# A change to a kernel

A Trainium2 kernel in raw Bass. Each change is traced through the code before it is run; then its result is given, and at the end why.

## The inputs

From the reference program:

~~~python
kernel_name = 'mk_dlrm_tower_d1_rec_r8_57a5f0'
~~~

The reference program's inputs, by name, type and shape:

~~~text
dense_ctx: float32 [1024, 16]
ids: int32 [1024, 16]
tbl_0: float32 [1250, 256]
tbl_1: float32 [1250, 256]
tbl_2: float32 [1250, 256]
tbl_3: float32 [12500, 256]
tbl_4: float32 [12500, 256]
tbl_5: float32 [1000, 256]
tbl_6: float32 [12500, 256]
tbl_7: float32 [1250, 256]
tbl_8: float32 [12500, 256]
tbl_9: float32 [12500, 256]
tbl_10: float32 [1250, 256]
tbl_11: float32 [1250, 256]
tbl_12: float32 [12500, 256]
tbl_13: float32 [1250, 256]
tbl_14: float32 [12500, 256]
tbl_15: float32 [1250, 256]
W_top1: float32 [64, 512]
b_top1: float32 [512]
W_top2: float32 [512, 256]
b_top2: float32 [256]
W_top3: float32 [256, 1]
L0_rec_Ws: float32 [3, 16, 256]
L0_rec_bs: float32 [3, 16]
~~~

## The kernel

This version passes the check below.

~~~python
import concourse.bass as bass
from concourse import mybir
from contextlib import ExitStack
def dlrm_tower(nc, dense_ctx, ids, tables, W_top1, b_top1, W_top2, b_top2, W_top3, layer_W, layer_b, out):
    fp32 = mybir.dt.float32
    i32 = mybir.dt.int32
    ALU = mybir.AluOpType
    ACT = mybir.ActivationFunctionType
    AX = mybir.AxisListType
    B, F = ids.shape
    L, O, E = layer_W.shape
    T = B // 128
    H = E // 128
    HB = H * 128
    D = dense_ctx.shape[1]
    C1 = W_top1.shape[1] // 128
    C2 = W_top2.shape[1] // 128
    KIN = L * O + D
    G8 = 128 // O
    NP = F // 2
    POOL_ROWS = [(0, 1, 15), (1, 2, 14), (12, 13, 3)]
    VEC_FIELDS = [14, 13, 11, 10, 9, 8, 7, 6, 5, 4, 3, 2]
    QUAD = 4
    RING_1 = 44
    RING = 44
    vec_segments = []
    at = 0
    for f in VEC_FIELDS:
        g, left = f + 1, F - 1 - f
        while left:
            n = min(left, RING_1 - at) if at < RING_1 else left
            vec_segments.append((f, g, n, at if at < RING_1 else at - RING_1, at))
            g, left, at = g + n, left - n, at + n
    VEC_PAIRS = at
    POOL_PAIRS = sum(n for _, _, n in POOL_ROWS)
    assert VEC_PAIRS + POOL_PAIRS == F * (F - 1) // 2 and VEC_PAIRS - RING_1 == RING
    NV = len(vec_segments)
    NPOOL = len(POOL_ROWS)
    VQ, PQ = VEC_PAIRS // QUAD, POOL_PAIRS // QUAD
    V0, V1, DIAG, PROJ, V2, P0, V3, P1, V4, V5 = range(10)
    USES = 10
    SETS = {V0: [("v", q) for q in range(0, 4)], V1: [("v", q) for q in range(4, 8)],
            DIAG: [("d", q) for q in range(4)], V2: [("v", q) for q in range(8, 12)],
            P0: [("p", q) for q in range(0, 4)], V3: [("v", q) for q in range(12, 16)],
            P1: [("p", q) for q in range(4, PQ)], V4: [("v", q) for q in range(16, 20)],
            V5: [("v", q) for q in range(20, VQ)]}
    ORDER = sorted(SETS)
    NS = len(ORDER)
    RELUED = 5
    SQUARES = 2
    FPS = F // SQUARES
    OPERANDS = [7, 6, 5, 4, 3, 2, 1]
    NOP = len(OPERANDS)
    def set_pairs(u):
        return QUAD * len(SETS[u]) // 4
    def operand_at(m, p):
        return (m + NOP * p) % 2
    def last_segment(f_list):
        return max(i for i, s in enumerate(vec_segments) if s[0] in f_list)
    freed_after = [last_segment([f for f in VEC_FIELDS if f // 2 == n]) + 1 for n in OPERANDS]
    def segments_before_quad(q):
        need = QUAD * (q + 1)
        return min(i for i, s in enumerate(vec_segments) if s[4] + s[2] >= need) + 1
    def pool_rows_before_quad(q):
        total = 0
        for i, (_, _, n) in enumerate(POOL_ROWS):
            total += n
            if total >= QUAD * (q + 1):
                return i + 1
    def ring_guard(seg):
        _, _, n, slot, number = seg
        first_turn = number < RING_1
        readers = []
        for u, quads in SETS.items():
            for kind, q in quads:
                if kind != "v":
                    continue
                for s in range(QUAD * q, QUAD * q + QUAD):
                    turn1 = s < RING_1
                    if turn1 != first_turn and slot <= (s if turn1 else s - RING_1) < slot + n:
                        readers.append(u)
        return (1 if first_turn else 0), max(readers) if readers else None
    CH = 4
    OC = O // CH
    def count(per_tile, t, n):
        return per_tile * (t + 2) + n
    ctx = ExitStack()
    with ctx:
        def sb(name, shape, dt=fp32):
            return ctx.enter_context(nc.sbuf_tensor(name, shape, dt))
        def ps(name, shape):
            return ctx.enter_context(nc.psum_tensor(name, shape, fp32))
        def sem(name):
            return ctx.enter_context(nc.semaphore(name))
        ids_sb = sb("ids_sb", [128, 2, F], i32)
        X = [sb(f"X{p}", [128, F, E]) for p in range(2)]
        XT = [sb(f"XT{p}", [128, F, HB]) for p in range(2)]
        vec_pairs = sb("vec_pairs", [128, RING, HB])
        pool_pairs = sb("pool_pairs", [128, POOL_PAIRS, HB])
        squares = sb("squares", [128, F, HB])
        relued = sb("relued", [128, RELUED, 512])
        partial = sb("partial", [128, 4, 128])
        proj = sb("proj", [128, 4, 128])
        cross = sb("cross", [128, O, F * F])
        mlp_in = [sb(f"mlp_in{p}", [128, KIN]) for p in range(2)]
        mlp_inT = sb("mlp_inT", [KIN, 128])
        hidden1 = sb("hidden1", [128, C1, 128])
        hidden2 = sb("hidden2", [128, C2, 128])
        tick_word = sb("tick_word", [1, 1])
        y_row = sb("y_row", [1, 2, 128])
        ident = sb("ident", [128, 128])
        pick_in_32 = sb("pick_in_32", [128, 32])
        spread32 = sb("spread32", [O, 4, 32])
        layer_rows = sb("layer_rows", [L * O, E])
        bias_in = sb("bias_in", [O, 1])
        WT = sb("WT", [128, H, 64])
        bias0 = sb("bias0", [128, 2])
        bias12 = sb("bias12", [128, 2 * O])
        w1 = sb("w1", [KIN, C1, 128])
        w2 = sb("w2", [128, C1, C2 * 128])
        w3 = sb("w3", [128, C2])
        b1 = sb("b1", [128, C1])
        b2 = sb("b2", [128, C2])
        turn_bank = ps("turn_bank", [128, 512])
        operand_bank = [ps(f"operand_bank{i}", [128, 512]) for i in range(2)]
        work_bank = [ps(f"work_bank{i}", [128, 512]) for i in range(2)]
        sum_bank = ps("sum_bank", [128, 512])
        proj_bank = ps("proj_bank", [128, 512])
        misc_bank = ps("misc_bank", [128, 512])
        z0_ps = misc_bank[:, 0:O]
        mlp_inT_ps = misc_bank[0:KIN, 128:256]
        ids_in = [sem(f"ids_in{p}") for p in range(2)]
        dense_in = [sem(f"dense_in{p}") for p in range(2)]
        y_out = [sem(f"y_out{p}") for p in range(2)]
        gathered = [sem(f"gathered{f}") for f in range(F)]
        weights_in = sem("weights_in")
        mlp_weights_in = sem("mlp_weights_in")
        tick = sem("tick")
        const_pool = sem("const_pool")
        const_vec = sem("const_vec")
        setup_vec = sem("setup_vec")
        setup_pe = sem("setup_pe")
        setup_act = sem("setup_act")
        turned = sem("turned")
        xt_ready = sem("xt_ready")
        operand_ready = sem("operand_ready")
        vec_done = sem("vec_done")
        pool_done = sem("pool_done")
        squared = sem("squared")
        work_filled = sem("work_filled")
        work_drained = sem("work_drained")
        set_summed = sem("set_summed")
        sums_copied = sem("sums_copied")
        z0_ready = sem("z0_ready")
        z0_kept = sem("z0_kept")
        proj_ready = sem("proj_ready")
        crossed = sem("crossed")
        cross_summed = sem("cross_summed")
        mlp_pe = sem("mlp_pe")
        mlp_act = sem("mlp_act")
        MA = C1 + C2 + 2
        block = ctx.enter_context(nc.Block())
        def steps(step):
            step(0, 0, 0, True, True, False)
            with nc_loop[0](0, (T - 2) // 2) as i:
                step(2 * i + 1, 1, i, True, True, True)
                step(2 * i + 2, 0, i, True, True, True)
            step(T - 1, 1, (T - 2) // 2, True, False, True)
            step(T, 0, (T - 2) // 2, False, False, True)
        nc_loop = [None]
        @block.sync
        def _(sp):
            def fetch_ids(t, p, first):
                if not first:
                    sp.wait_ge(turned, NP * (t - 1))
                sp.dma_start(ids_sb[:, p, :], ids[bass.ds(t * 128, 128), :]).then_inc(ids_in[p], 16)
            def fetch_dense(t, p, first):
                if not first:
                    sp.wait_ge(mlp_pe, count(4, t - 2, 1))
                sp.dma_start(mlp_in[p][:, L * O:KIN],
                             dense_ctx[bass.ds(t * 128, 128), :]).then_inc(dense_in[p], 16)
            def store(t, p):
                sp.wait_ge(mlp_act, count(MA, t, MA))
                sp.dma_start(out[bass.ds(t * 128, 128), :].rearrange("b o -> o b"),
                             y_row[0:1, p, :]).then_inc(y_out[p], 16)
            fetch_ids(0, 0, True)
            for p in range(2):
                sp.nop().then_inc(y_out[p], 16)
            fetch_ids(1, 1, True)
            sp.dma_start(layer_rows[:, :], layer_W.rearrange("l o e -> (l o) e")).then_inc(weights_in, 16)
            sp.dma_start(bias12[:, :], layer_b.rearrange("l o -> (l o)")[None, O:L * O]
                         .to_broadcast([128, 2 * O])).then_inc(weights_in, 16)
            with nc.allow_non_contiguous_dma(reason="16 biases, once"):
                sp.dma_start(bias_in[:, :], layer_b[0:1, :].rearrange("l o -> o l")).then_inc(weights_in, 16)
            fetch_dense(0, 0, True)
            fetch_dense(1, 1, True)
            sp.dma_start(w1[:, :, :], W_top1.rearrange("k (c n) -> k c n", n=128)).then_inc(mlp_weights_in, 16)
            sp.dma_start(w2[:, :, :], W_top2.rearrange("(c k) n -> k c n", k=128)).then_inc(mlp_weights_in, 16)
            with nc.allow_non_contiguous_dma(reason="768 biases and 256 weights, once"):
                sp.dma_start(w3[:, :], W_top3.rearrange("(c k) o -> k (c o)", k=128)).then_inc(mlp_weights_in, 16)
                sp.dma_start(b1[:, :], b_top1.rearrange("(c k) -> k c", k=128)).then_inc(mlp_weights_in, 16)
                sp.dma_start(b2[:, :], b_top2.rearrange("(c k) -> k c", k=128)).then_inc(mlp_weights_in, 16)
            with sp.Fori(0, (T - 2) // 2) as i:
                fetch_ids(2 * i + 2, 0, False)
                fetch_ids(2 * i + 3, 1, False)
                fetch_dense(2 * i + 2, 0, False)
                store(2 * i, 0)
                fetch_dense(2 * i + 3, 1, False)
                store(2 * i + 1, 1)
            store(T - 2, 0)
            store(T - 1, 1)
            for p in range(2):
                sp.wait_ge(y_out[p], 16 * (T // 2 + 1))
        @block.gpsimd
        def _(pool):
            def take_waits(n):
                pool.wait_ge(const_pool, 2)
                if not (isinstance(n, int) and n == 0):
                    pool.wait_ge(tick, n)
                pool.tensor_tensor(tick_word[:, :], ident[0:1, 0:1], ident[0:1, 0:1], ALU.mult).then_inc(tick, 1)
            def gathers(t, p, k):
                first = isinstance(k, int) and k == 0
                pool.wait_ge(ids_in[p], 16 * (k + 1))
                if not first:
                    for f in range(F):
                        pool.wait_ge(gathered[f], 16 * t)
                    pool.wait_ge(turned, NP * (t - 1))
                    pool.wait_ge(operand_ready, NOP * (t - 2) + NOP // 2 + 1)
                    take_waits(2 * (t - 2))
                elif t == 1:
                    for f in range(F):
                        pool.wait_ge(gathered[f], 16)
                for f in reversed(range(F)):
                    if f == F // 2 - 1 and not first:
                        pool.wait_ge(operand_ready, NOP * (t - 1))
                        take_waits(2 * (t - 2) + 1)
                    pool.indirect_dma_start(
                        X[p][:, f, :], None, tables[f][:, :],
                        bass.IndirectOffsetOnAxis(ap=ids_sb[:, p, f:f + 1], axis=0)).then_inc(gathered[f], 16)
            def pairs(t, p):
                at = 0
                pool.wait_ge(xt_ready, NP * (t + 1))
                if not (isinstance(t, int) and t == 0):
                    pool.wait_ge(work_filled, USES * t)
                for f, g, n in POOL_ROWS:
                    pool.tensor_tensor(pool_pairs[:, at:at + n, :],
                                       XT[p][:, f:f + 1, :].to_broadcast([128, n, HB]),
                                       XT[p][:, g:g + n, :], ALU.mult).then_inc(pool_done, 1)
                    at += n
            pool.memset(ident[:, :], 0.0).then_inc(const_pool, 1)
            gathers(0, 0, 0)
            pool.wait_ge(const_pool, 1)
            pool.affine_select(out=ident[:, :], in_=ident[:, :], compare_op=ALU.not_equal, fill=1.0,
                               base=0, pattern=[[-1, 128]], channel_multiplier=1).then_inc(const_pool, 1)
            gathers(1, 1, 0)
            pairs(0, 0)
            with pool.Fori(0, (T - 2) // 2) as i:
                gathers(2 * i + 2, 0, i + 1)
                pairs(2 * i + 1, 1)
                gathers(2 * i + 3, 1, i + 1)
                pairs(2 * i + 2, 0)
            pairs(T - 1, 1)
        @block.scalar
        def _(act):
            def turn_copy(t, p, n, first=False):
                m = NP - 1 - n
                act.wait_ge(turned, NP * t + m + 1)
                if m == 0 and not first:
                    act.wait_ge(vec_done, NV * (t - 1))
                    act.wait_ge(pool_done, NPOOL * (t - 1))
                    act.wait_ge(squared, SQUARES * (t - 1))
                    act.wait_ge(work_filled, USES * (t - 2) + PROJ + 1)
                act.activation(XT[p][:, 2 * n:2 * n + 2, :], turn_bank[:, :], ACT.Copy).then_inc(xt_ready, 1)
            def square(t, p, i, first):
                if i == 0:
                    act.wait_ge(xt_ready, NP * (t + 1))
                    if not first:
                        act.wait_ge(work_filled, USES * (t - 1) + DIAG + 1)
                act.activation(squares[:, i * FPS:(i + 1) * FPS, :], XT[p][:, i * FPS:(i + 1) * FPS, :],
                               ACT.Square).then_inc(squared, 1)
            def relu_set(t, u, first):
                s = ORDER.index(u)
                act.wait_ge(work_filled, USES * t + u + 1)
                if s >= RELUED:
                    act.wait_ge(set_summed, NS * t + s - RELUED + 1)
                elif not first:
                    act.wait_ge(set_summed, NS * t)
                cols = 128 * set_pairs(u)
                twice = u != DIAG
                act.activation(relued[:, s % RELUED, 0:cols], work_bank[u % 2][:, 0:cols], ACT.Relu,
                               bias=bias0[:, 1:2] if twice else bias0[:, 0:1],
                               scale=2.0 if twice else 1.0).then_inc(work_drained, 1)
            def copy_sums(t):
                act.wait_ge(set_summed, NS * (t + 1))
                act.activation(partial[:, :, :], sum_bank[:, :], ACT.Copy).then_inc(sums_copied, 1)
            def copy_proj(t, first):
                act.wait_ge(work_filled, USES * t + PROJ + 1)
                if not first:
                    act.wait_ge(proj_ready, t)
                act.activation(proj[:, :, :], work_bank[PROJ % 2][:, :], ACT.Copy).then_inc(work_drained, 1)
            def sum_cross(t, p, l, c):
                act.wait_ge(crossed, count(2 * CH, t, CH * l + c + 1))
                for o in range(OC * c, OC * c + OC):
                    last = act.activation(cross[:, o, :], cross[:, o, :], ACT.Relu,
                                          bias=bias12[:, O * l + o:O * l + o + 1],
                                          accum_out=mlp_in[p][:, O * (l + 1) + o:O * (l + 1) + o + 1])
                last.then_inc(cross_summed, 1)
            def mlp(t, p, k, part):
                act.wait_ge(mlp_pe, count(4, t, part + 1))
                if part == 0:
                    act.activation(mlp_inT[:, :], mlp_inT_ps, ACT.Copy).then_inc(mlp_act, 1)
                elif part == 1:
                    for c in range(C1):
                        act.activation(hidden1[:, c, :], turn_bank[:, c * 128:(c + 1) * 128], ACT.Relu,
                                       bias=b1[:, c:c + 1]).then_inc(mlp_act, 1)
                elif part == 2:
                    for c in range(C2):
                        act.activation(hidden2[:, c, :], turn_bank[:, c * 128:(c + 1) * 128], ACT.Relu,
                                       bias=b2[:, c:c + 1]).then_inc(mlp_act, 1)
                else:
                    act.wait_ge(y_out[p], 16 * (k + 1))
                    act.activation(y_row[0:1, p, :], turn_bank[0:1, 256:384], ACT.Copy).then_inc(mlp_act, 1)
            def step(t, p, k, front, fetch, back):
                first = isinstance(t, int) and t == 0
                q = 1 - p
                if back:
                    copy_sums(t - 1)
                if front:
                    square(t, p, 0, first)
                if back:
                    sum_cross(t - 1, q, 0, 0)
                    sum_cross(t - 1, q, 0, 1)
                if front:
                    relu_set(t, V0, first)
                if fetch:
                    turn_copy(t + 1, q, 7, first)
                if back:
                    sum_cross(t - 1, q, 0, 2)
                    sum_cross(t - 1, q, 0, 3)
                if fetch:
                    turn_copy(t + 1, q, 6)
                if front:
                    relu_set(t, V1, first)
                    square(t, p, 1, first)
                    relu_set(t, DIAG, first)
                    copy_proj(t, first)
                if fetch:
                    turn_copy(t + 1, q, 5)
                    turn_copy(t + 1, q, 4)
                if back:
                    sum_cross(t - 1, q, 1, 0)
                    sum_cross(t - 1, q, 1, 1)
                if front:
                    relu_set(t, V2, first)
                if fetch:
                    turn_copy(t + 1, q, 3)
                if back:
                    sum_cross(t - 1, q, 1, 2)
                if front:
                    relu_set(t, P0, first)
                if fetch:
                    turn_copy(t + 1, q, 2)
                if back:
                    sum_cross(t - 1, q, 1, 3)
                if fetch:
                    turn_copy(t + 1, q, 1)
                if front:
                    relu_set(t, V3, first)
                if fetch:
                    turn_copy(t + 1, q, 0)
                if front:
                    relu_set(t, P1, first)
                if back:
                    mlp(t - 1, q, k, 0)
                    mlp(t - 1, q, k, 1)
                if front:
                    relu_set(t, V4, first)
                if back:
                    mlp(t - 1, q, k, 2)
                if front:
                    relu_set(t, V5, first)
                if back:
                    mlp(t - 1, q, k, 3)
            act.wait_ge(setup_pe, 1)
            act.wait_ge(const_vec, 1)
            for h in range(H):
                act.activation(WT[:, h, 0:O], work_bank[0][:, 48 * h:48 * h + O], ACT.Copy).then_inc(setup_act, 1)
                act.activation(WT[:, h, 2 * O:4 * O], work_bank[0][:, 48 * h + O:48 * h + 3 * O],
                               ACT.Copy).then_inc(setup_act, 1)
            for i in range(2):
                act.activation(bias0[:, i:i + 1], work_bank[0][:, 128:129], ACT.Copy,
                               scale=1.0 + i).then_inc(setup_act, 1)
            act.wait_ge(setup_act, 6)
            act.wait_ge(mlp_weights_in, 80)
            act.nop().then_inc(cross_summed, 2 * 2 * CH)
            act.nop().then_inc(mlp_act, 2 * MA)
            for n in reversed(range(NP)):
                turn_copy(0, 0, n, True)
            nc_loop[0] = act.Fori
            steps(step)
        @block.tensor
        def _(pe):
            def turn(t, p, n, first=False):
                m = NP - 1 - n
                for f in (2 * n + 1, 2 * n):
                    pe.wait_ge(gathered[f], 16 * (t + 1))
                if not (first and m == 0):
                    pe.wait_ge(xt_ready, NP * t + m)
                if m == 0 and not first:
                    pe.wait_ge(mlp_act, count(MA, t - 3, MA))
                for i in range(2):
                    for h in range(H):
                        last = pe.transpose(turn_bank[:, 256 * i + 128 * h:256 * i + 128 * h + 128],
                                            X[p][:, 2 * n + i, 128 * h:128 * h + 128], ident[:, :])
                last.then_inc(turned, 1)
            def operand(t, p, m, first=False):
                n = OPERANDS[m]
                if m >= 2:
                    pe.wait_ge(vec_done, NV * t + freed_after[m - 2])
                elif not first:
                    pe.wait_ge(vec_done, NV * (t - 1) + freed_after[NOP - 2 + m])
                for f in (2 * n, 2 * n + 1):
                    pe.wait_ge(gathered[f], 16 * (t + 1))
                for i in range(2):
                    for h in range(H):
                        last = pe.transpose(
                            operand_bank[operand_at(m, p)][:, 256 * i + 128 * h:256 * i + 128 * h + 128],
                            X[p][:, 2 * n + i, 128 * h:128 * h + 128], ident[:, :])
                last.then_inc(operand_ready, 1)
            def wait_work_bank(t, u, first):
                if not (first and u < 2):
                    pe.wait_ge(work_drained, USES * t + u - 1)
            def contract(t, u, first):
                wait_work_bank(t, u, first)
                for kind in ("v", "p", "d"):
                    quads = [q for k, q in SETS[u] if k == kind]
                    if quads and kind == "v":
                        pe.wait_ge(vec_done, NV * t + segments_before_quad(quads[-1]))
                    elif quads and kind == "p":
                        pe.wait_ge(pool_done, NPOOL * t + pool_rows_before_quad(quads[-1]))
                    elif quads:
                        pe.wait_ge(squared, SQUARES * (t + 1))
                for h in range(H):
                    n = set_pairs(u)
                    for j in range(4):
                        kind, q = SETS[u][n * j // QUAD]
                        slot = QUAD * q + n * j % QUAD
                        if kind == "v" and slot >= RING_1:
                            slot -= RING_1
                        src = {"v": vec_pairs, "p": pool_pairs, "d": squares}[kind]
                        last = pe.matmul(work_bank[u % 2][32 * j:32 * j + 32, 0:128 * n], WT[:, h, 0:32],
                                         src[:, slot:slot + n, 128 * h:128 * h + 128],
                                         start=(h == 0), stop=(h == H - 1))
                last.then_inc(work_filled, 1)
            def add_sets(t, uses, first):
                s = ORDER.index(uses[-1])
                pe.wait_ge(work_drained, USES * t + uses[-1] + 1)
                if uses[0] == ORDER[0] and not first:
                    pe.wait_ge(sums_copied, t)
                for u in uses:
                    s = ORDER.index(u)
                    j = s % 4
                    cols = 128 * set_pairs(u)
                    pe.matmul(sum_bank[32 * j:32 * j + 32, 0:cols], pick_in_32[:, :], relued[:, s % RELUED, 0:cols],
                              start=(s < 4), stop=(s + 4 >= NS)).then_inc(set_summed, 1)
            def project(t, p, first):
                wait_work_bank(t, PROJ, first)
                for h in range(H):
                    for j in range(4):
                        last = pe.matmul(work_bank[PROJ % 2][32 * j:32 * j + 32, :], WT[:, h, 32:64],
                                         XT[p][:, 4 * j:4 * j + 4, 128 * h:128 * h + 128],
                                         start=(h == 0), stop=(h == H - 1))
                last.then_inc(work_filled, 1)
            def turn_proj(t):
                pe.wait_ge(work_drained, USES * t + PROJ + 1)
                pe.wait_ge(crossed, count(2 * CH, t - 1, 2 * CH))
                for i in range(4):
                    last = pe.transpose(proj_bank[:, 128 * i:128 * i + 128], proj[:, i, :], ident[:, :])
                last.then_inc(proj_ready, 1)
            def finish_z0(t):
                pe.wait_ge(sums_copied, t + 1)
                pe.wait_ge(z0_kept, count(1, t - 1, 1))
                for k in range(4):
                    last = pe.matmul(z0_ps, partial[:, k, :], pick_in_32[:, 0:O], start=(k == 0), stop=(k == 3))
                last.then_inc(z0_ready, 1)
            def mlp(t, p, k, part):
                if part == 0:
                    pe.wait_ge(cross_summed, count(2 * CH, t, 2 * CH))
                    pe.wait_ge(z0_kept, count(1, t, 1))
                    pe.wait_ge(dense_in[p], 16 * (k + 1))
                    pe.matmul(mlp_inT_ps, mlp_in[p][:, :], ident[:, :], start=True, stop=True).then_inc(mlp_pe, 1)
                elif part == 1:
                    pe.wait_ge(mlp_act, count(MA, t, 1))
                    pe.wait_ge(xt_ready, NP * T if isinstance(t, int) and t >= T - 2 else NP * (t + 3))
                    for c in range(C1):
                        last = pe.matmul(turn_bank[:, c * 128:(c + 1) * 128], w1[:, c, :], mlp_inT[:, :],
                                         start=True, stop=True)
                    last.then_inc(mlp_pe, 1)
                elif part == 2:
                    pe.wait_ge(mlp_act, count(MA, t, 1 + C1))
                    for m in range(C2):
                        for c in range(C1):
                            last = pe.matmul(turn_bank[:, m * 128:(m + 1) * 128], w2[:, c, m * 128:(m + 1) * 128],
                                             hidden1[:, c, :], start=(c == 0), stop=(c == C1 - 1))
                    last.then_inc(mlp_pe, 1)
                else:
                    pe.wait_ge(mlp_act, count(MA, t, 1 + C1 + C2))
                    for m in range(C2):
                        last = pe.matmul(turn_bank[0:1, 256:384], w3[:, m:m + 1], hidden2[:, m, :],
                                         start=(m == 0), stop=(m == C2 - 1))
                    last.then_inc(mlp_pe, 1)
            def step(t, p, k, front, fetch, back):
                first = isinstance(t, int) and t == 0
                q = 1 - p
                if front and not first:
                    operand(t, p, 2)
                    operand(t, p, 3)
                if back:
                    finish_z0(t - 1)
                if front:
                    if not first:
                        operand(t, p, 4)
                    contract(t, V0, first)
                if fetch:
                    turn(t + 1, q, 7)
                if front and not first:
                    operand(t, p, 5)
                if fetch:
                    turn(t + 1, q, 6)
                if front:
                    contract(t, V1, first)
                    contract(t, DIAG, first)
                    project(t, p, first)
                if fetch:
                    turn(t + 1, q, 5)
                if front:
                    operand(t, p, 6)
                if fetch:
                    turn(t + 1, q, 4)
                if front:
                    contract(t, V2, first)
                if fetch:
                    turn(t + 1, q, 3)
                if front:
                    add_sets(t, (V0, V1, DIAG, V2), first)
                    contract(t, P0, first)
                if fetch:
                    turn(t + 1, q, 2)
                if front:
                    turn_proj(t)
                if fetch:
                    turn(t + 1, q, 1)
                if front:
                    contract(t, V3, first)
                if fetch:
                    turn(t + 1, q, 0)
                    operand(t + 1, q, 0)
                if front:
                    contract(t, P1, first)
                if back:
                    mlp(t - 1, q, k, 0)
                    mlp(t - 1, q, k, 1)
                if front:
                    contract(t, V4, first)
                if fetch:
                    operand(t + 1, q, 1)
                if back:
                    mlp(t - 1, q, k, 2)
                if front:
                    contract(t, V5, first)
                    add_sets(t, (P0, V3, P1, V4), first)
                if back:
                    mlp(t - 1, q, k, 3)
                if front:
                    add_sets(t, (V5,), first)
            pe.wait_ge(const_pool, 2)
            pe.wait_ge(const_vec, 1)
            pe.wait_ge(weights_in, 48)
            for h in range(H):
                pe.transpose(work_bank[0][:, 48 * h:48 * h + 48], layer_rows[:, 128 * h:128 * h + 128],
                             ident[0:L * O, 0:L * O])
            pe.matmul(work_bank[0][:, 128:129], spread32[:, :, :], bias_in[:, :], start=True,
                      stop=True).then_inc(setup_pe, 1)
            pe.nop().then_inc(mlp_pe, 2 * 4)
            pe.wait_ge(setup_act, 6)
            for m, n in enumerate(reversed(range(NP))):
                turn(0, 0, n, True)
                if m < 6:
                    operand(0, 0, m, True)
            pe.wait_ge(mlp_weights_in, 80)
            nc_loop[0] = pe.Fori
            steps(step)
        @block.vector
        def _(vec):
            def segments(t, p, fields, first):
                for i, seg in enumerate(vec_segments):
                    f, g, n, slot, _ = seg
                    if f not in fields:
                        continue
                    m = OPERANDS.index(f // 2)
                    vec.wait_ge(operand_ready, NOP * t + m + 1)
                    vec.wait_ge(xt_ready, NP * t + NP - (g // 2))
                    back, use = ring_guard(seg)
                    if use is not None and not (first and back):
                        vec.wait_ge(work_filled, USES * (t - back) + use + 1)
                    col = 256 * (f % 2)
                    vec.tensor_tensor(vec_pairs[:, slot:slot + n, :],
                                      operand_bank[operand_at(m, p)][:, None, col:col + HB].to_broadcast([128, n, HB]),
                                      XT[p][:, g:g + n, :], ALU.mult).then_inc(vec_done, 1)
            def keep_z0(t, p):
                vec.wait_ge(z0_ready, t + 1)
                vec.wait_ge(mlp_pe, count(4, t - 2, 1))
                vec.tensor_copy(mlp_in[p][:, 0:O], z0_ps).then_inc(z0_kept, 1)
            def cross_products(t, p, l):
                if l == 0:
                    vec.wait_ge(z0_kept, count(1, t, 1))
                    vec.wait_ge(proj_ready, t + 1)
                    vec.wait_ge(cross_summed, count(2 * CH, t - 1, 2 * CH))
                else:
                    vec.wait_ge(cross_summed, count(2 * CH, t, CH))
                z = mlp_in[p][:, None, O * l:O * l + O, None].to_broadcast([128, OC, O, F])
                P = proj_bank[:, :].rearrange("p (x l o) -> p l o x", l=2, o=O)
                for c in range(CH):
                    vec.tensor_tensor(cross[:, OC * c:OC * c + OC, :].rearrange("p o (g x) -> p o g x", x=F),
                                      z, P[:, l, OC * c:OC * c + OC, None, :].to_broadcast([128, OC, O, F]),
                                      ALU.mult).then_inc(crossed, 1)
            def step(t, p, k, front, fetch, back):
                first = isinstance(t, int) and t == 0
                if front:
                    segments(t, p, (14, 13, 11, 10, 9), first)
                if back:
                    keep_z0(t - 1, 1 - p)
                    cross_products(t - 1, 1 - p, 0)
                if front:
                    segments(t, p, (8, 7, 6), first)
                if back:
                    cross_products(t - 1, 1 - p, 1)
                if front:
                    segments(t, p, (5, 4, 3, 2), first)
            vec.memset(WT[:, :, :], 0.0).then_inc(setup_vec, 1)
            vec.wait_ge(const_pool, 2)
            vec.tensor_reduce(pick_in_32[:, :], ident[:, :].rearrange("p (j c) -> p c j", c=32),
                              AX.X, ALU.add).then_inc(setup_vec, 1)
            vec.tensor_copy(spread32[:, :, :], ident[0:O, None, 0:32].to_broadcast([O, 4, 32])).then_inc(setup_vec, 1)
            vec.wait_ge(setup_vec, 3)
            vec.nop().then_inc(const_vec, 1)
            vec.nop().then_inc(z0_kept, 2)
            vec.nop().then_inc(crossed, 2 * 2 * CH)
            nc_loop[0] = vec.Fori
            steps(step)
_TABLES = [f"tbl_{f}" for f in range(16)]
_INS = ["dense_ctx", "ids"] + _TABLES + ["W_top1", "b_top1", "W_top2", "b_top2", "W_top3", "L0_rec_Ws", "L0_rec_bs"]
_OUTS = [((1024, 1), "float32")]
def kernel(**inputs):
    import numpy as _np
    import concourse.bacc as _bacc
    from concourse import mybir as _mybir
    from concourse.bass_utils import run_bass_kernel_spmd as _run
    nc = _bacc.Bacc("TRN2", target_bir_lowering=False, num_devices=1)
    arrays, args = {}, {}
    for name in _INS:
        a = _np.ascontiguousarray(inputs[name])
        arrays[f"in_{name}"] = a
        args[name] = nc.dram_tensor(f"in_{name}", a.shape, _mybir.dt.from_np(a.dtype), kind="ExternalInput").ap()
    shape, dtype = _OUTS[0]
    y = nc.dram_tensor("out_y", shape, _mybir.dt.from_np(_np.dtype(dtype)), kind="ExternalOutput").ap()
    dlrm_tower(nc, args["dense_ctx"], args["ids"], [args[n] for n in _TABLES], args["W_top1"], args["b_top1"],
               args["W_top2"], args["b_top2"], args["W_top3"], args["L0_rec_Ws"], args["L0_rec_bs"], y)
    r = _run(nc, [arrays], core_ids=[0])
    return r.results[0]["out_y"]
~~~

## The check

Each version is built for the chip and then run in the instruction-level simulator with its race detector on. The run must end, and the outputs must be finite and agree with the reference within bounds. A version can fail by a data race, a semaphore race, a deadlock, NaN or inf, wrong values, a read of memory that it has not written, or a refusal by the build. The simulator fills memory that was never written with NaN and refuses most reads of bytes that still belong to an earlier tile. The race detector takes semaphore waits and drains, with what follows from them, as order. Queue order serves between TensorE's matmuls and transposes, except in the row-tile case below; on another engine it does not order a compute instruction's write after an earlier compute instruction's read, whatever the distance. It also counts as data races, when nothing orders them, two engines on one PSUM bank and 32-partition quadrant, reads included; two matmuls from different row tiles of one tiling mode into one bank and quadrant; and two Pool instructions in which different Q7 cores both read or both write the same 16 partitions, the cores being counted from each operand's start partition. A wait on an engine's compute instruction covers its earlier compute instructions. Most reads of SBUF or PSUM bytes last written under another tensor's name are refused, padding included.

## Change 1, to the kernel above

~~~diff
--- before.py
+++ after.py
@@ -18,8 +18,8 @@
     KIN = L * O + D
     G8 = 128 // O
     NP = F // 2
-    POOL_ROWS = [(0, 1, 15), (1, 2, 14), (12, 13, 3)]
-    VEC_FIELDS = [14, 13, 11, 10, 9, 8, 7, 6, 5, 4, 3, 2]
+    POOL_ROWS = [(0, 1, 15), (4, 5, 11), (12, 13, 3), (13, 14, 2), (14, 15, 1)]
+    VEC_FIELDS = [11, 10, 9, 8, 7, 6, 5, 3, 2, 1]
     QUAD = 4
     RING_1 = 44
     RING = 44
@@ -37,24 +37,22 @@
     NV = len(vec_segments)
     NPOOL = len(POOL_ROWS)
     VQ, PQ = VEC_PAIRS // QUAD, POOL_PAIRS // QUAD
-    V0, V1, DIAG, PROJ, V2, P0, V3, P1, V4, V5 = range(10)
+    DIAG, V0, PROJ, P0, V1, P1, V2, V3, V4, V5 = range(10)
     USES = 10
-    SETS = {V0: [("v", q) for q in range(0, 4)], V1: [("v", q) for q in range(4, 8)],
-            DIAG: [("d", q) for q in range(4)], V2: [("v", q) for q in range(8, 12)],
-            P0: [("p", q) for q in range(0, 4)], V3: [("v", q) for q in range(12, 16)],
-            P1: [("p", q) for q in range(4, PQ)], V4: [("v", q) for q in range(16, 20)],
+    SETS = {DIAG: [("d", q) for q in range(4)], V0: [("v", q) for q in range(0, 4)],
+            P0: [("p", q) for q in range(0, 4)], V1: [("v", q) for q in range(4, 8)],
+            P1: [("p", q) for q in range(4, PQ)], V2: [("v", q) for q in range(8, 12)],
+            V3: [("v", q) for q in range(12, 16)], V4: [("v", q) for q in range(16, 20)],
             V5: [("v", q) for q in range(20, VQ)]}
     ORDER = sorted(SETS)
     NS = len(ORDER)
     RELUED = 5
     SQUARES = 2
     FPS = F // SQUARES
-    OPERANDS = [7, 6, 5, 4, 3, 2, 1]
+    OPERANDS = [5, 4, 3, 2, 1, 0]
     NOP = len(OPERANDS)
     def set_pairs(u):
         return QUAD * len(SETS[u]) // 4
-    def operand_at(m, p):
-        return (m + NOP * p) % 2
     def last_segment(f_list):
         return max(i for i, s in enumerate(vec_segments) if s[0] in f_list)
     freed_after = [last_segment([f for f in VEC_FIELDS if f // 2 == n]) + 1 for n in OPERANDS]
@@ -179,13 +177,7 @@
                     sp.wait_ge(mlp_pe, count(4, t - 2, 1))
                 sp.dma_start(mlp_in[p][:, L * O:KIN],
                              dense_ctx[bass.ds(t * 128, 128), :]).then_inc(dense_in[p], 16)
-            def store(t, p):
-                sp.wait_ge(mlp_act, count(MA, t, MA))
-                sp.dma_start(out[bass.ds(t * 128, 128), :].rearrange("b o -> o b"),
-                             y_row[0:1, p, :]).then_inc(y_out[p], 16)
             fetch_ids(0, 0, True)
-            for p in range(2):
-                sp.nop().then_inc(y_out[p], 16)
             fetch_ids(1, 1, True)
             sp.dma_start(layer_rows[:, :], layer_W.rearrange("l o e -> (l o) e")).then_inc(weights_in, 16)
             sp.dma_start(bias12[:, :], layer_b.rearrange("l o -> (l o)")[None, O:L * O]
@@ -200,17 +192,15 @@
                 sp.dma_start(w3[:, :], W_top3.rearrange("(c k) o -> k (c o)", k=128)).then_inc(mlp_weights_in, 16)
                 sp.dma_start(b1[:, :], b_top1.rearrange("(c k) -> k c", k=128)).then_inc(mlp_weights_in, 16)
                 sp.dma_start(b2[:, :], b_top2.rearrange("(c k) -> k c", k=128)).then_inc(mlp_weights_in, 16)
-            with sp.Fori(0, (T - 2) // 2) as i:
-                fetch_ids(2 * i + 2, 0, False)
-                fetch_ids(2 * i + 3, 1, False)
+            fetch_ids(2, 0, False)
+            fetch_ids(3, 1, False)
+            with sp.Fori(0, (T - 4) // 2) as i:
                 fetch_dense(2 * i + 2, 0, False)
-                store(2 * i, 0)
+                fetch_ids(2 * i + 4, 0, False)
                 fetch_dense(2 * i + 3, 1, False)
-                store(2 * i + 1, 1)
-            store(T - 2, 0)
-            store(T - 1, 1)
-            for p in range(2):
-                sp.wait_ge(y_out[p], 16 * (T // 2 + 1))
+                fetch_ids(2 * i + 5, 1, False)
+            fetch_dense(T - 2, 0, False)
+            fetch_dense(T - 1, 1, False)
         @block.gpsimd
         def _(pool):
             def take_waits(n):
@@ -225,7 +215,7 @@
                     for f in range(F):
                         pool.wait_ge(gathered[f], 16 * t)
                     pool.wait_ge(turned, NP * (t - 1))
-                    pool.wait_ge(operand_ready, NOP * (t - 2) + NOP // 2 + 1)
+                    pool.wait_ge(operand_ready, NOP * (t - 2) + OPERANDS.index(F // 4) + 1)
                     take_waits(2 * (t - 2))
                 elif t == 1:
                     for f in range(F):
@@ -320,67 +310,67 @@
                 else:
                     act.wait_ge(y_out[p], 16 * (k + 1))
                     act.activation(y_row[0:1, p, :], turn_bank[0:1, 256:384], ACT.Copy).then_inc(mlp_act, 1)
+                    act.wait_ge(mlp_act, count(MA, t, MA))
+                    act.dma_start(out[bass.ds(t * 128, 128), :].rearrange("b o -> o b"),
+                                  y_row[0:1, p, :]).then_inc(y_out[p], 16)
             def step(t, p, k, front, fetch, back):
                 first = isinstance(t, int) and t == 0
                 q = 1 - p
                 if back:
                     copy_sums(t - 1)
                 if front:
-                    square(t, p, 0, first)
+                    relu_set(t, DIAG, first)
                 if back:
                     sum_cross(t - 1, q, 0, 0)
                     sum_cross(t - 1, q, 0, 1)
                 if front:
                     relu_set(t, V0, first)
-                if fetch:
-                    turn_copy(t + 1, q, 7, first)
                 if back:
                     sum_cross(t - 1, q, 0, 2)
                     sum_cross(t - 1, q, 0, 3)
                 if fetch:
+                    turn_copy(t + 1, q, 7, first)
                     turn_copy(t + 1, q, 6)
                 if front:
+                    copy_proj(t, first)
+                if fetch:
+                    turn_copy(t + 1, q, 5)
+                if front:
+                    relu_set(t, P0, first)
                     relu_set(t, V1, first)
-                    square(t, p, 1, first)
-                    relu_set(t, DIAG, first)
-                    copy_proj(t, first)
-                if fetch:
-                    turn_copy(t + 1, q, 5)
+                if fetch:
                     turn_copy(t + 1, q, 4)
+                if front:
+                    relu_set(t, P1, first)
+                    relu_set(t, V2, first)
                 if back:
                     sum_cross(t - 1, q, 1, 0)
                     sum_cross(t - 1, q, 1, 1)
-                if front:
-                    relu_set(t, V2, first)
                 if fetch:
                     turn_copy(t + 1, q, 3)
+                    turn_copy(t + 1, q, 2)
                 if back:
                     sum_cross(t - 1, q, 1, 2)
-                if front:
-                    relu_set(t, P0, first)
-                if fetch:
-                    turn_copy(t + 1, q, 2)
-                if back:
                     sum_cross(t - 1, q, 1, 3)
                 if fetch:
                     turn_copy(t + 1, q, 1)
-                if front:
-                    relu_set(t, V3, first)
-                if fetch:
                     turn_copy(t + 1, q, 0)
-                if front:
-                    relu_set(t, P1, first)
                 if back:
                     mlp(t - 1, q, k, 0)
                     mlp(t - 1, q, k, 1)
+                if fetch:
+                    square(t + 1, q, 0, False)
+                if back:
+                    mlp(t - 1, q, k, 2)
+                if front:
+                    relu_set(t, V3, first)
+                if fetch:
+                    square(t + 1, q, 1, False)
+                if back:
+                    mlp(t - 1, q, k, 3)
                 if front:
                     relu_set(t, V4, first)
-                if back:
-                    mlp(t - 1, q, k, 2)
-                if front:
                     relu_set(t, V5, first)
-                if back:
-                    mlp(t - 1, q, k, 3)
             act.wait_ge(setup_pe, 1)
             act.wait_ge(const_vec, 1)
             for h in range(H):
@@ -394,10 +384,16 @@
             act.wait_ge(mlp_weights_in, 80)
             act.nop().then_inc(cross_summed, 2 * 2 * CH)
             act.nop().then_inc(mlp_act, 2 * MA)
+            for p in range(2):
+                act.nop().then_inc(y_out[p], 16)
             for n in reversed(range(NP)):
                 turn_copy(0, 0, n, True)
+            for i in range(SQUARES):
+                square(0, 0, i, True)
             nc_loop[0] = act.Fori
             steps(step)
+            for p in range(2):
+                act.wait_ge(y_out[p], 16 * (T // 2 + 1))
         @block.tensor
         def _(pe):
             def turn(t, p, n, first=False):
@@ -424,7 +420,7 @@
                 for i in range(2):
                     for h in range(H):
                         last = pe.transpose(
-                            operand_bank[operand_at(m, p)][:, 256 * i + 128 * h:256 * i + 128 * h + 128],
+                            operand_bank[m % 2][:, 256 * i + 128 * h:256 * i + 128 * h + 128],
                             X[p][:, 2 * n + i, 128 * h:128 * h + 128], ident[:, :])
                 last.then_inc(operand_ready, 1)
             def wait_work_bank(t, u, first):
@@ -512,66 +508,59 @@
             def step(t, p, k, front, fetch, back):
                 first = isinstance(t, int) and t == 0
                 q = 1 - p
+                if back:
+                    finish_z0(t - 1)
                 if front and not first:
                     operand(t, p, 2)
+                if front:
+                    contract(t, DIAG, first)
+                    contract(t, V0, first)
+                if front and not first:
                     operand(t, p, 3)
-                if back:
-                    finish_z0(t - 1)
-                if front:
-                    if not first:
-                        operand(t, p, 4)
-                    contract(t, V0, first)
                 if fetch:
                     turn(t + 1, q, 7)
-                if front and not first:
+                if front:
+                    project(t, p, first)
+                if fetch:
+                    turn(t + 1, q, 6)
+                    turn(t + 1, q, 5)
+                if front:
+                    operand(t, p, 4)
+                    contract(t, P0, first)
+                    contract(t, V1, first)
+                if fetch:
+                    turn(t + 1, q, 4)
+                if front:
+                    add_sets(t, (DIAG, V0, P0, V1), first)
+                    contract(t, P1, first)
                     operand(t, p, 5)
-                if fetch:
-                    turn(t + 1, q, 6)
-                if front:
-                    contract(t, V1, first)
-                    contract(t, DIAG, first)
-                    project(t, p, first)
-                if fetch:
-                    turn(t + 1, q, 5)
-                if front:
-                    operand(t, p, 6)
-                if fetch:
-                    turn(t + 1, q, 4)
-                if front:
                     contract(t, V2, first)
                 if fetch:
                     turn(t + 1, q, 3)
-                if front:
-                    add_sets(t, (V0, V1, DIAG, V2), first)
-                    contract(t, P0, first)
-                if fetch:
                     turn(t + 1, q, 2)
                 if front:
                     turn_proj(t)
                 if fetch:
                     turn(t + 1, q, 1)
-                if front:
-                    contract(t, V3, first)
-                if fetch:
                     turn(t + 1, q, 0)
-                    operand(t + 1, q, 0)
-                if front:
-                    contract(t, P1, first)
                 if back:
                     mlp(t - 1, q, k, 0)
                     mlp(t - 1, q, k, 1)
+                if fetch:
+                    operand(t + 1, q, 0)
+                if back:
+                    mlp(t - 1, q, k, 2)
+                if front:
+                    contract(t, V3, first)
+                if back:
+                    mlp(t - 1, q, k, 3)
                 if front:
                     contract(t, V4, first)
                 if fetch:
                     operand(t + 1, q, 1)
-                if back:
-                    mlp(t - 1, q, k, 2)
                 if front:
                     contract(t, V5, first)
-                    add_sets(t, (P0, V3, P1, V4), first)
-                if back:
-                    mlp(t - 1, q, k, 3)
-                if front:
+                    add_sets(t, (P1, V2, V3, V4), first)
                     add_sets(t, (V5,), first)
             pe.wait_ge(const_pool, 2)
             pe.wait_ge(const_vec, 1)
@@ -583,10 +572,10 @@
                       stop=True).then_inc(setup_pe, 1)
             pe.nop().then_inc(mlp_pe, 2 * 4)
             pe.wait_ge(setup_act, 6)
-            for m, n in enumerate(reversed(range(NP))):
+            for n in reversed(range(NP)):
                 turn(0, 0, n, True)
-                if m < 6:
-                    operand(0, 0, m, True)
+                if n in OPERANDS[0:4]:
+                    operand(0, 0, OPERANDS.index(n), True)
             pe.wait_ge(mlp_weights_in, 80)
             nc_loop[0] = pe.Fori
             steps(step)
@@ -605,7 +594,7 @@
                         vec.wait_ge(work_filled, USES * (t - back) + use + 1)
                     col = 256 * (f % 2)
                     vec.tensor_tensor(vec_pairs[:, slot:slot + n, :],
-                                      operand_bank[operand_at(m, p)][:, None, col:col + HB].to_broadcast([128, n, HB]),
+                                      operand_bank[m % 2][:, None, col:col + HB].to_broadcast([128, n, HB]),
                                       XT[p][:, g:g + n, :], ALU.mult).then_inc(vec_done, 1)
             def keep_z0(t, p):
                 vec.wait_ge(z0_ready, t + 1)
@@ -627,16 +616,16 @@
             def step(t, p, k, front, fetch, back):
                 first = isinstance(t, int) and t == 0
                 if front:
-                    segments(t, p, (14, 13, 11, 10, 9), first)
+                    segments(t, p, (11, 10, 9, 8), first)
                 if back:
                     keep_z0(t - 1, 1 - p)
                     cross_products(t - 1, 1 - p, 0)
                 if front:
-                    segments(t, p, (8, 7, 6), first)
+                    segments(t, p, (7, 6, 5), first)
                 if back:
                     cross_products(t - 1, 1 - p, 1)
                 if front:
-                    segments(t, p, (5, 4, 3, 2), first)
+                    segments(t, p, (3, 2, 1), first)
             vec.memset(WT[:, :, :], 0.0).then_inc(setup_vec, 1)
             vec.wait_ge(const_pool, 2)
             vec.tensor_reduce(pick_in_32[:, :], ident[:, :].rearrange("p (j c) -> p c j", c=32),
~~~

### Trace

1. The hunks, in order.
- `POOL_ROWS` and `VEC_FIELDS` are redistributed: Pool takes 15+11+3+2+1 = 32 pairs, Vector 4+5+6+7+8+9+10+12+13+14 = 88. NPOOL = 5.
- Uses are renumbered: DIAG 0, V0 1, PROJ 2, P0 3, V1 4, P1 5, V2 6, V3 7, V4 8, V5 9. The work bank is `u % 2`. `OPERANDS` has 6 entries and the operand bank is `m % 2`.
- Sync: `store` and the `y_out` seeds and final waits leave; the fetch order changes.
- Pool: the first `operand_ready` wait changes.
- ScalarE: the store to `out` moves here, `step` is reordered, squares run one tile ahead, and the `y_out` seeds and final waits arrive.
- TensorE: bank index, `step` order, prologue.
- Vector: bank index, field groups.

2. Constants. T = 1024/128 = 8, F = 16, NP = 8. `mlp_pe` starts at 8, and tile j's part 0 brings it to 4(j+2)+1. The assert holds: 88+32 = 120, 88−44 = 44.
Segments as (index: field, start, n): 0: 11,0,4; 1: 10,4,5; 2: 9,9,6; 3: 8,15,7; 4: 7,22,8; 5: 6,30,9; 6: 5,39,5; 7: 5,44,5; 8: 3,49,12; 9: 2,61,13; 10: 1,74,14. NV = 11.
`freed_after` = [2,4,6,8,10,11].
`vec_done` needed: V0 (16 pairs) 4, V1 (32) 6, V2 (48) 8, V3 (64) 10, V4 and V5 11. P0 needs 2 Pool rows, P1 needs 5.
`ring_guard`, second turn: segment 7 (slots 0–4) waits for V0; segment 8 (5–16) for V1; segment 9 (17–29) for V1; segment 10 (30–43) for V2. First turn, against the previous tile: segment 0 waits for V2, 1–3 for V3 or V4, 4–5 for V4 or V5, 6 for V5.

3. Does the new Sync order block the ids? The sequence is ids 2, ids 3, dense 2, ids 4, dense 3, ids 5, dense 4, ids 6, dense 5, ids 7, dense 6, dense 7.
- `fetch_dense(t)` waits `mlp_pe >= count(4, t-2, 1)` = 4t+1, which is part 0 of tile t−2, issued in TensorE step t−1.
- ids 4 sits behind dense 2, so behind `mlp(0, part 0)` in step 1. Step 1 needs only gathers up to tile 2 (`turn(2, …)`), which needs ids 2, already issued.
- ids 5 sits behind `mlp(1, 0)` in step 2, which needs gathers 3. Pool runs gathers 2, pairs 1, gathers 3, pairs 2, gathers 4. `gathers(4)` precedes `pairs(3)`, needed in step 3; ids 4 arrives after step 1. No cycle forms.
- Overwrite of `ids_sb[:, p]` by ids t: `turned >= 8(t−1)` means tile t−2 is turned, and `turn` waited on `gathered` for it. The same wait orders the `ids_in[p]` increment after Pool's earlier wait on it.

4. Can the gathers overwrite `X[p]` early? Of fields 15..8, operands n = 5, 4 (m = 0, 1) read 11..8. `OPERANDS.index(4) + 1` = 2 gives `operand_ready >= 6(t−2)+2`, exactly those two. Fields 7..0 wait for 6(t−1). Increments come in order m = 0..5 per tile: the prologue gives 0..3 (n = 5,4,3,2), step 0 gives 4 and 5, then 0 and 1 of the next tile. `gathers(t+1)` needs operand 5 of tile t−1, from step t−1, so `turn(t+1, 7)` in step t is fed.

5. Operand banks. `operand(m)` writes the bank of m−2 and waits `freed_after[m-2]`. m = 0 waits `freed_after[4]` = 10 of the previous tile (bank 0, n = 1, segment 9); m = 1 waits 11 (bank 1, segment 10). In the prologue, m = 2 needs segments 0 and 1, which need `xt_ready >= 8 − 12//2` = 2 and 3; turns 7, 6, 5, 4 precede it. m = 3 needs segment 3, `xt_ready >= 4`. Both are met.

6. Does step t deadlock across engines?
- `finish_z0(t−1)` needs `copy_sums`, first on ScalarE. `operand(t,2)` needs segments 0, 1, whose guards lie in step t−1. DIAG needs the squares of step t−1. V0 needs 4 segments, which Vector issues first; operand 1 came in step t−1.
- `turn(t+1,7)` waits `mlp_act` for tile t−2, finished in step t−1. ScalarE reaches its copy after the layer-0 `sum_cross`, fed by Vector after `keep_z0`.
- `project` needs relu DIAG. `turn 6` and `turn 5` match ScalarE's copy 7, copy 6, `copy_proj`, copy 5. `operand 4` needs segment 5, which needs operand 3, already issued. P0 needs relu V0; V1 needs `copy_proj`.
- `turn 4` needs copy 5. `add_sets` needs `work_drained` 10t+5 (relu V1), and on `set_summed` relu V1 (s = 3) waits only for 9t. P1 needs relu P0. `operand 5` needs segment 7, guarded by V0. V2 needs relu V1.
- relu P1 is s = 4. relu V2 is s = 5 and waits 9t+1, given by the first `add_sets`.
- `turn 3`, `turn 2`: the copies follow `sum_cross(1,0..1)`, fed by Vector's layer 1, which waits only for the layer-0 sums. `turn_proj` waits for the same `crossed`.
- mlp part 1 needs `xt_ready` 8(t+2), copy 0. `operand(t+1,0)` needs segment 9, guarded by V1. V3 needs relu P1. V4 needs relu V2 and segment 10, which needs operand 5 and V2. V5 needs relu V3, which ScalarE issues after mlp part 2 and before part 3. All precede their waiters.
`work_drained` increments follow u = 0..9 on ScalarE, matching TensorE's fill order.

7. Squares ahead. `square(t+1, 0)` waits `work_filled >= 10t+1`, DIAG of tile t, the last reader of `squares`; half 1 follows that wait. DIAG(t+1) waits `squared >= 2(t+2)`. The prologue supplies tile 0, after `xt_ready >= 8`.

8. `XT` overwrite. Copy 7 of tile t+1 waits `vec_done` 11t, `pool_done` 5t, `squared` 2t and `work_filled` 10(t−1)+3, which cover all readers of tile t−1.

9. `turn_bank`. `turn(t+2,7)` waits for all `mlp_act` of tile t−1; MLP parts chain through `mlp_act` and `mlp_pe`. `misc_bank`: `finish_z0(t)` follows part 1 of tile t−1, which waited for ScalarE's read; part 0 waits `z0_kept`.

10. The moved store. ScalarE issues plain DMAs through HWDGE, as the Trainium skill, "DMA: Bandwidth & Descriptors", states; no cast occurs. `act.wait_ge(mlp_act, count(MA, t, MA))` orders it after the `y_row` write. For p = 0, tiles 0, 2, 4, 6 have k = 0, 1, 2, 3, so the waits are 16, 32, 48, 64; for p = 1, tiles 1, 3, 5, 7 have the same k. Each wait covers the seed and all earlier stores on that slot, and the next store is issued after it. The final value is 80 = 16·5. The seeds precede every store on the same queue.

11. Sums. V5 is still s = 8, j = 0, 256 columns, accumulating. s = 0..3 use `start` in separate quadrants over 512 columns; `relued` slot reuse waits `set_summed` 9t+s−4. `pool_pairs` is rewritten after `work_filled >= 10t`. Each pair f<g is formed once: fields 0, 4, 12, 13, 14 on Pool, 1–3 and 5–11 on Vector. Field 1 reads column 256 of operand n = 0.

12. No fault was found. The riskiest new access is the early rewrite of `squares`, closed by `act.wait_ge(work_filled, USES * (t - 1) + DIAG + 1)`; next is the store from `y_row`, closed by the `mlp_act` and `y_out` waits. The version is expected to pass.

Verdict before the run: it passes the check (chance of passing: 80 in 100).

### Result

The version passed the check.

## Why change 1 passed

A near version failed with a semaphore race:

~~~text
SemaphoreRace: The program ends on core 0 but no engine of the core is ordered after these semaphore increments. Wait for each on core 0 before the program ends (a plain Pool drain also waits for Pool's own DMAs):
  semaphore $104 y_out0: Activation (I-1028) (incremented it to 80)
  semaphore $105 y_out1: Activation (I-1091) (incremented it to 80)
~~~

From that version to this one:

~~~diff
--- before.py
+++ after.py
@@ -393,4 +393,6 @@
             nc_loop[0] = act.Fori
             steps(step)
+            for p in range(2):
+                act.wait_ge(y_out[p], 16 * (T // 2 + 1))
         @block.tensor
         def _(pe):
~~~

The change moves the store to `out` from the Sync queue to ScalarE, and here the completion waits move with it. Each `y_out[p]` starts at 16 from `act.nop().then_inc(y_out[p], 16)` and gains 16 from each of four stores, ending at 80. The wait inside `mlp`, `act.wait_ge(y_out[p], 16 * (k + 1))`, reaches only 64 at k = 3. It covers the first three stores of a slot and not the fourth.

The near version lacked `act.wait_ge(y_out[p], 16 * (T // 2 + 1))` after `steps(step)`. Its message names `y_out0` and `y_out1` incremented to 80 with no engine ordered after them; I-1028 and I-1091 are likely the stores of tiles 6 and 7. This version waits for 16·5 = 80 on both, as the old kernel did with `sp.wait_ge` at the end of Sync.

The deciding rule comes from the message: some engine must be ordered after every DMA's semaphore increment before the program ends. The Trainium skill, "DMA: Bandwidth & Descriptors", agrees in part: only the full increment shows that a DMA's data has landed. What the chip does with an unawaited last store was not run.

The trace in hindsight. The forecast was right. Step 10 decided it: it counted the `y_out` waits 16, 32, 48, 64 and the final value 80. It did not say that the closing waits are the only ones covering the last two stores, and step 12 ranked `squares` as the larger risk.

Step 6 has a false clause: "segment 5, which needs operand 3". Segment 5 is field 6, and `OPERANDS.index(3)` is 2, so it needs operand m = 2; m = 3 feeds segments 6 and 7. Both are issued before `operand(t, p, 4)`, so the conclusion holds.

The result settles, for the simulator, that the reordered steps neither deadlock nor race.

To carry over. When an output DMA moves to another engine's queue, list every wait on its completion semaphore and count the increments to the end. A wait that guards slot reuse leaves the last store of each slot uncovered, so some engine of the core must be ordered after the full value before the program ends (a wait for it serves; for Pool's own DMAs a plain Pool drain also serves).
